# A change to a kernel

A Trainium2 kernel in raw Bass. Each change is traced through the code before it is run; then its result is given, and at the end why.

## The inputs

The reference program's inputs, by name, type and shape:

~~~text
x: float32 [3125, 128]
src: int32 [100000]
dst: int32 [100000]
edge_attr_64: float32 [100000, 64]
L0_gnn_W_self1: float32 [128, 128]
L0_gnn_W_neigh1: float32 [128, 128]
L0_gnn_b1: float32 [128]
L0_gnn_W_self2: float32 [128, 128]
L0_gnn_W_neigh2: float32 [128, 128]
L0_gnn_b2: float32 [128]
L1_gnn_W1: float32 [320, 128]
L1_gnn_b1: float32 [128]
L1_gnn_W2: float32 [128, 128]
L1_gnn_b2: float32 [128]
L1_gnn_Wn: float32 [128, 128]
L1_gnn_bn: float32 [128]
L1_gnn_gamma: float32 [128]
L1_gnn_beta: float32 [128]
L2_gnn_W: float32 [128, 128]
L2_gnn_b: float32 [128]
L2_gnn_gamma: float32 [128]
L2_gnn_beta: float32 [128]
L3_gnn_W: float32 [128, 128]
L3_gnn_b: float32 [128]
L3_gnn_gamma: float32 [128]
L3_gnn_beta: float32 [128]
L3_gnn_gin_eps: float32 [1]
~~~

## The kernel

This version passes the check below. Parts that the changes do not touch are left out, as marked.

~~~python
from contextlib import ExitStack
import concourse.bass as bass
from concourse import mybir
F32 = mybir.dt.float32
BF16 = mybir.dt.bfloat16
I32 = mybir.dt.int32
I16 = mybir.dt.int16
ALU = mybir.AluOpType
ACT = mybir.ActivationFunctionType
P = 128
N = 3125
E = 100000
D = 128
R = 64
EPS = 1e-5
NT = (N + P - 1) // P
NP = NT * P
TAIL = N - (NT - 1) * P
# ... lines 19 to 26 left out
CH = 4
CHUNKS = [(c, min(CH, NT - c)) for c in range(0, NT, CH)]
NFULL = NT // CH
PAIRS = NFULL // 2
NC = len(CHUNKS)
PAIR = [(k, min(2 * CH, NT - k)) for k in range(0, NT, 2 * CH)]
SLOTS = 4
EARLY = 5
# ... lines 35 to 42 left out
LATE = J * (NB + 1) + J * NB
# ... lines 44 to 47 left out
SCANS = 6
assert NC * 512 >= NP and NC < 8
def build(nc, t, out, x1_d, xa_d, xb_d, table_d, late_d):
    ctx = ExitStack()
    with ctx:
# ... lines 53 to 56 left out
        adj = sb("adj", [P, NT, NP], BF16)
        arena = sb("arena", [P, 13248], F32)
        late = sb("late", [P, LATE], F32)
# ... lines 60 to 62 left out
        w_a = sb("w_a", [P, D], F32)
        w_b = sb("w_b", [P, D], F32)
        w_c = sb("w_c", [P, D], F32)
        bias_b = sb("bias_b", [P, D], F32)
        gamma_b = sb("gamma_b", [P, D], F32)
        beta_b = sb("beta_b", [P, D], F32)
        ident_f = sb("ident_f", [P, P], F32)
# ... lines 70 to 72 left out
        dinv = sb("dinv", [P, NT], F32)
        std_deg = sb("std_deg", [P, NT], F32)
        stats = sb("stats", [P, CH * 2, 6], F32)
        mv = sb("mv", [P, 2 * CH, 2], F32)
        nbias = sb("nbias", [P, 2 * CH], F32)
        scaled = sb("scaled", [P, 2 * CH], F32)
        std = sb("std", [P, 2 * CH], F32)
        rstd = sb("rstd", [P, 2 * CH], F32)
        cols = sb("cols", [P, 8], F32)
# ... lines 82 to 85 left out
        parts = [arena[:, 1600 * q:1600 * (q + 1)].bitcast(BF16).rearrange("p (k d) -> p k d", d=D)
                 for q in range(3)]
        xn = arena[:, 4800:8000].rearrange("p (k d) -> p k d", d=D)
        self_t = arena[:, 8000:8512]
        agg_t = arena[:, 8512:9024]
# ... lines 91 to 120 left out
        def edge(a, n):
            return arena[:, a:a + n]
# ... lines 123 to 129 left out
        w_e = [edge(9280 + 128 * u, 128) for u in range(2)]
        oh_e = [edge(9536 + 96 * v, 96).rearrange("p (j w) -> p j w", j=J) for v in range(SLOTS)]
        def tiles(a, n):
            return arena[:, a:a + n * D].rearrange("p (k d) -> p k d", d=D)
        def thirds(a, n):
            return [arena[:, a + 64 * n * q:a + 64 * n * (q + 1)].bitcast(BF16).rearrange("p (k d) -> p k d", d=D)
                    for q in range(3)]
        up_node = [tiles(3776, CH)] * 6 + [tiles(3008, 1)]
# ... lines 138 to 145 stand in the diff
        def third(a):
            return a[:, :, :].rearrange("p s j -> p (s j)")[:, 0:CH * D].rearrange("p (j d) -> p j d", d=D)
# ... lines 148 to 153 stand in the diff
        g_agg = room[:, 2 * NP:3 * NP]
        g_x = room[:, 3 * NP:4 * NP].rearrange("p (k d) -> p k d", d=D)
        g0 = 4 * NP
# ... lines 157 to 161 left out
        ps = ctx.enter_context(nc.psum_tensor("ps", [P, 8, 512], F32))
        phase_ends = sem("phase_ends")
        loads = [sem(f"loads{i}") for i in range(10)]
        v_own = sem("v_own")
# ... lines 166 to 184 left out
        agg_ready = sem("agg_ready")
        self_ready = sem("self_ready")
        agg_out = sem("agg_out")
        self_out = sem("self_out")
        lin_ready = sem("lin_ready")
        lin_used = sem("lin_used")
        var_ready = sem("var_ready")
        std_ready = sem("std_ready")
        hi_ready = sem("hi_ready")
        res_ready = sem("res_ready")
        mid_ready = sem("mid_ready")
        low_ready = sem("low_ready")
        proj_t = sem("proj_t")
# ... lines 198 to 220 left out
        wt_ready = sem("wt_ready")
        eps_ready = sem("eps_ready")
        gin_ready = sem("gin_ready")
        gin_out = sem("gin_out")
# ... lines 225 to 227 left out
        norm_ready = sem("norm_ready")
        normed = sem("normed")
        xb_ready = sem("xb_ready")
        agg_zero = sem("agg_zero")
        xs_ready = sem("xs_ready")
# ... lines 233 to 242 left out
        gx_ready = sem("gx_ready")
# ... lines 244 to 250 left out
        def phase_end(eng, n):
            eng.drain().then_inc(phase_ends, 1)
            eng.wait_ge(phase_ends, 5 * n)
        def wait_from_one(eng, s, n):
            if not (isinstance(n, int) and n == 0):
                eng.wait_ge(s, n)
# ... lines 257 to 289 left out
        def blocks(eng, iteration):
            with eng.Fori(1, SEG0) as i:
                iteration(i)
            for c in range(EARLY):
                i0 = SEG0 + SEG * c
                iteration(i0, c, 0)
                iteration(i0 + 1, c, 1)
                with eng.Fori(i0 + 2, min(i0 + SEG, NB // SLOTS - 1)) as i:
# ... lines 298 to 306 stand in the diff
        class Count:
            def __init__(self, eng, s):
                self.eng, self.s, self.n = eng, s, 0
            def add(self, inst):
                self.n += 1
                inst.then_inc(self.s, 1)
            def wait(self):
                self.eng.wait_ge(self.s, self.n)
        def over(b, nt):
            return b[:, :].rearrange("p (a d) -> p a d", a=1).broadcast_to([P, nt, D])
        def x1_wait(eng, c):
            eng.wait_ge(x1_loaded[c > 0], 16 if c == 0 else 16 * (NC - 1))
        def bcast(v, n=P):
            return v.rearrange("(a d) -> a d", a=1).broadcast_to([n, v.shape[0]])
        def col(v):
            return v.rearrange("(d a) -> d a", a=1)
        ONES, X, H, MLP, X2, X3 = range(SCANS)
# ... lines 324 to 326 left out
        def scan(eng, s, tile, before=None, after=None):
            if before is not None:
                before()
            scan_end(eng, 2 * s + 1)
            tile(s, 0, P, True, False)
            with eng.Fori(1, ET - 1) as i:
                tile(s, i, P, False, False)
            tile(s, ET - 1, ETAIL, False, True)
            if after is not None:
                after()
            scan_end(eng, 2 * s + 2)
        def loaded(s):
# ... lines 339 to 345 left out
        def _(sp):
# ... lines 347 to 400 left out
            def store_table(rows, n):
                def store():
                    sp.dma_start(table_d[:, :].rearrange("(k p) d -> p k d", p=P), rows).then_inc(table_stored, 16)
                    sp.wait_ge(table_stored, 16 * n)
                return store
# ... lines 406 to 445 left out
            def for_update():
                sp.dma_start(w_a[:, :], t["L1_gnn_Wn"]).then_inc(update_loaded, 16)
                sp.dma_start(gamma_b[:, :], bcast(t["L1_gnn_gamma"])).then_inc(update_loaded, 16)
                sp.dma_start(beta_b[:, :], bcast(t["L1_gnn_beta"])).then_inc(update_loaded, 16)
# ... lines 450 to 461 left out
            with sp.Else():
# ... lines 463 to 465 left out
                sp.dma_start(w_b[:, :], bcast(t["L1_gnn_bn"])).then_inc(bn_loaded, 16)
                x1_rows(0)
                def iteration(i, c=None, r=None, u=None):
# ... lines 469 to 471 left out
                    if r == 1:
                        sp.wait_ge(xb_ready, c + 1)
                        x1_rows(c + 1)
                blocks(sp, iteration)
                b = bases(sp, base_regs, NB // SLOTS - 1)
# ... lines 477 to 509 stand in the diff
                if nt == 2 * CH:
                    sp.dma_start(out[k0 * P:(k0 + nt) * P, :].rearrange("(k p) d -> p k d", p=P),
                                 xn[:, k0:k0 + nt, :]).then_inc(out_stored, 16)
                else:
                    sp.dma_start(out[k0 * P:N, :], xn[0:TAIL, k0, :]).then_inc(out_stored, 16)
            sp.wait_ge(out_stored, 16 * len(PAIR))
        @block.gpsimd
        def _(pool):
# ... lines 518 to 521 left out
            g.wait()
# ... lines 523 to 534 left out
            def x_less_hi(c):
                k0, nt = CHUNKS[c]
                pool.wait_ge(hi_ready, c + 1)
                if c >= 2:
                    pool.wait_ge(low_ready, c - 1)
                pool.tensor_tensor(res[c % 2][:, 0:nt, :], xn[:, k0:k0 + nt, :], parts[0][:, k0:k0 + nt, :],
                                   ALU.subtract).then_inc(res_ready, 1)
# ... lines 542 to 552 left out
            def scan_tile(s, i, n, first, last):
# ... lines 554 to 568 left out
            flag = is_general(pool)
# ... lines 570 to 579 left out
            pool.drain().then_inc(phase_ends, 1)
            for u in range(2):
                pool.wait_ge(stored[0][u], 16 * len(stores(0, u)))
            def gather(i, v):
                passed(pool, idx_ready, i, v)
                passed(pool, z_ready, i, v, back=SLOTS)
                pool.sem_inc(gather_mark, 1)
# ... lines 587 to 598 left out
            phase_end(pool, 6)
            with pool.If_ne(flag, 0):
                pool.wait_ge(update_loaded, 48)
                for c, (k0, nt) in enumerate(CHUNKS):
                    x1_wait(pool, c)
# ... lines 604 to 612 stand in the diff
            pe.wait_ge(prep_ready, 1)
            pe.wait_ge(g_own, 9)
            n = 0
            for half in range(2):
                for a, v in enumerate((p_comb, p_lo, p_drel, p_src)):
# ... lines 618 to 628 left out
            def counts(i, q, b, all_before=False):
                v, h, bank = unit(q), q % 4 // 2, q % 4
# ... lines 631 to 640 left out
            def c1_sum(c, terms):
                k0, nt = CHUNKS[c]
                bank = c1_banks(c)[2]
# ... lines 644 to 783 left out
            def layer(call, linear, aggregate, peeled=0, begun=0):
                for i in range(peeled):
                    pair(call, linear, aggregate, i, begun)
                with pe.Fori(peeled, PAIRS) as i:
                    pair(call, linear, aggregate, i)
                k0, nt = CHUNKS[-1]
                aggregate(call, PAIRS, 0, k0 * P, nt)
                own_t(call, NFULL, nt)
                linear(call, NFULL, nt)
# ... lines 793 to 881 left out
            def update_tiles(c, some, bank, bias):
                if some[0] == 0:
                    if c == 0:
                        pe.wait_ge(update_loaded, 48)
                        pe.wait_ge(bn_loaded, 16)
                    if c < EARLY:
                        b = settled(c)
                        pe.wait_ge(win_added[b % SLOTS], b // SLOTS + 1)
                        pe.wait_ge(lin_used, 2 * NC + c)
                for j in some:
                    k = CHUNKS[c][0] + j
                    o = ps[:, bank, j * D:(j + 1) * D]
                    pe.matmul(o, agg_all[:, k * P:(k + 1) * P], w_a[:, :], start=True, stop=False)
                    last = pe.matmul(o, ident_f[:, :], bias[:, :], start=False, stop=True)
                if some[-1] == CHUNKS[c][1] - 1:
                    last.then_inc(lin_ready, 1)
# ... lines 898 to 932 left out
            def update(c):
                if c >= 4:
                    pe.wait_ge(lin_used, 2 * NC + c - 3)
                for j in range(CHUNKS[c][1]):
                    k = CHUNKS[c][0] + j
                    o = ps[:, 2 + c % 4, j * D:(j + 1) * D]
                    pe.matmul(o, agg_all[:, k * P:(k + 1) * P], w_a[:, :], start=True, stop=False)
                    last = pe.matmul(o, ident_f[:, :], bias_b[:, :], start=False, stop=True)
                last.then_inc(lin_ready, 1)
# ... lines 942 to 968 stand in the diff
                for c in range(NC):
                    update(c)
# ... lines 971 to 1000 stand in the diff
                pe.wait_ge(bn_relu, g + 1)
                if g >= 2:
                    pe.wait_ge(out_ready, g - 1)
                for j in range(nt):
                    k = k0 + j
                    o = ps[:, 2 * (g % 2) + j // CH, (j % CH) * D:(j % CH + 1) * D]
                    for q in range(3):
                        pe.matmul(o, ident_h[:, :], parts[q][:, k, :], start=(q == 0), stop=False)
# ... lines 1009 to 1011 left out
        def _(act):
# ... lines 1013 to 1017 left out
            for n in range(8):
                half, a = n // 4, n % 4
                dst = (comb, lo_h, drel_words, src_words)[a]
# ... lines 1021 to 1089 left out
            def split(call, scale=None):
                for c, (k0, nt) in enumerate(CHUNKS):
                    if scale is None:
                        act.activation(parts[0][:, k0:k0 + nt, :], xn[:, k0:k0 + nt, :], ACT.Copy).then_inc(hi_ready, 1)
                    else:
                        for k in range(k0, k0 + nt):
                            last = act.activation(parts[0][:, k, :], xn[:, k, :], ACT.Copy, scale=scale[:, k:k + 1])
                        last.then_inc(hi_ready, 1)
                for c, (k0, nt) in enumerate(CHUNKS):
                    act.wait_ge(res_ready, call * NC + c + 1)
                    act.activation(parts[1][:, k0:k0 + nt, :], res[c % 2][:, 0:nt, :], ACT.Copy).then_inc(mid_ready, 1)
            roots = [0]
            def root(nt, o=0):
                roots[0] += 1
                act.wait_ge(var_ready, roots[0])
                act.activation(std[:, o:o + nt], mv[:, o:o + nt, 1], ACT.Sqrt, bias=cols[:, 7:8]).then_inc(std_ready, 1)
            def self_chunks(call, read, n_read, scale=1.0, then=None):
                for c, (k0, nt) in enumerate(CHUNKS):
                    act.wait_ge(self_ready, call * NC + c + 1)
                    act.wait_ge(read, n_read + c)
                    act.activation(self_t[:, 0:nt * P], ps[:, 2, 0:nt * P], ACT.Copy, scale=scale).then_inc(self_out, 1)
                    if then is not None:
                        then(c, k0, nt)
# ... lines 1113 to 1122 left out
            def idle(s):
                scan_end(act, 2 * s + 1)
                scan_end(act, 2 * s + 2)
# ... lines 1126 to 1180 left out
            def norm_factors():
                norms[0] += 1
                act.wait_ge(norm_ready, norms[0])
            def up_norm_1(c):
                norm_factors()
                for j in range(CHUNKS[c][1]):
                    last = act.activation(up_node[c][:, j, :], up_node[c][:, j, :], ACT.Identity,
                                          scale=rstd[:, j:j + 1], bias=nbias[:, j:j + 1])
                last.then_inc(normed, 1)
            def up_norm_2(c):
                k0, nt = CHUNKS[c]
                norm_factors()
                for j in range(nt):
                    act.activation(xn[:, k0 + j, :], up_node[c][:, j, :], ACT.Identity,
                                   scale=rstd[:, CH + j:CH + j + 1], bias=nbias[:, CH + j:CH + j + 1])
                    last = act.activation(up_node[c][:, j, :], up_node[c][:, j, :], ACT.Identity,
                                          scale=scaled[:, j:j + 1], bias=scaled[:, CH + j:CH + j + 1])
# ... lines 1198 to 1205 left out
            before = roots[0]
# ... lines 1207 to 1233 left out
            def norm_1(c):
                norm_factors()
                for j in range(CHUNKS[c][1]):
                    last = act.activation(node3[c % 3][:, j, :], node3[c % 3][:, j, :], ACT.Identity,
                                          scale=rstd[:, j:j + 1], bias=nbias[:, j:j + 1])
                last.then_inc(normed, 1)
            def norm_2(c):
                k0, nt = CHUNKS[c]
                norm_factors()
                if c >= 3:
                    act.wait_ge(low_ready, 2 * NC + c - 2)
                for j in range(nt):
                    act.activation(res3[c % 3][:, j, :], node3[c % 3][:, j, :], ACT.Identity,
                                   scale=scaled[:, j:j + 1], bias=scaled[:, CH + j:CH + j + 1])
                    last = act.activation(xn[:, k0 + j, :], node3[c % 3][:, j, :], ACT.Identity,
                                          scale=rstd[:, CH + j:CH + j + 1], bias=nbias[:, CH + j:CH + j + 1])
                last.then_inc(xs_ready, 1)
                act.wait_ge(xs_ready, c + 1)
                act.activation(parts[0][:, k0:k0 + nt, :], res3[c % 3][:, 0:nt, :], ACT.Copy).then_inc(hi_ready, 1)
            def mid(c):
# ... lines 1254 to 1259 stand in the diff
                    root(n)
            def weight():
                act.wait_ge(proj_t, 2 * NC + 1)
                act.activation(w_c[:, :], ps[:, 7, 0:P], ACT.Copy).then_inc(wt_ready, 1)
            with act.If_ne(flag, 0):
                for n in range(NC + 2):
                    if n < NC:
                        root(CHUNKS[n][1])
                    if n - 1 in range(NC):
                        root(CHUNKS[n - 1][1], CH)
# ... lines 1270 to 1273 left out
                    if n >= 2:
                        mid(n - 2)
# ... lines 1276 to 1309 stand in the diff
                               bias=cols[:, 6:7], scale=cols[:, 5:6]).then_inc(bn_relu, 1)
            for k0, nt in PAIR:
                root(nt)
        @block.vector
        def _(dve):
            own = Count(dve, v_own)
            dve.memset(cols[:, 7:8], EPS)
            dve.memset(cols[:, 6:7], 0.0).then_inc(zero_ready, 1)
# ... lines 1318 to 1327 left out
            own.wait()
# ... lines 1329 to 1335 left out
            own.wait()
            dve.scalar_tensor_tensor(out=p_comb[0:GRP, :], in0=hi_i[0:GRP, :], scalar=float(WIN_A),
                                     in1=p_rel[0:GRP, :], op0=ALU.mult, op1=ALU.add).then_inc(prep_ready, 1)
# ... lines 1339 to 1341 left out
            own.wait()
# ... lines 1343 to 1485 left out
            def sums_out(s):
                def leave():
                    dve.wait_ge(hot_used, (s + 1) * ET)
                    dst = agg_all if s == MLP else g_agg
                    for c, (k0, nt) in enumerate(CHUNKS):
                        dve.tensor_copy(dst[:, k0 * P:(k0 + nt) * P], ps[:, c, 0:nt * P])
                return leave
# ... lines 1493 to 1580 left out
            def statistics(c, o, rows):
                nt = CHUNKS[c][1]
                for j in range(nt):
                    own.add(dve.bn_stats(stats[:, o + j, :], rows[:, j, :]))
                own.wait()
                for j in range(nt):
                    last = dve.bn_aggr(mv[:, o + j, :], stats[:, o + j, :])
                last.then_inc(var_ready, 1)
                roots[0] += 1
                asked[c, o] = roots[0]
# ... lines 1591 to 1606 left out
            def up_residual(c, bank):
                nt = CHUNKS[c][1]
                dve.wait_ge(x1_loaded[0], 16 * (c + 1))
                dve.wait_ge(lin_ready, 2 * NC + c + 1)
                if c > 0:
                    dve.wait_ge(low_ready, 2 * NC + c)
                dve.scalar_tensor_tensor(out=up_node[c], in0=bank_of(bank, nt), scalar=0.0, in1=up_x1[c],
                                         op0=ALU.max, op1=ALU.add).then_inc(lin_used, 1)
                dve.wait_ge(lin_used, 2 * NC + c + 1)
                own.add(dve.tensor_tensor(up_x1[c], up_x1[c], over(beta_b, nt), ALU.add))
                statistics(c, 0, up_node[c])
# ... lines 1618 to 1695 left out
            def residual(c):
# ... lines 1697 to 1699 left out
                if c >= 3:
                    dve.wait_ge(hi_ready, 2 * NC + c - 2)
                dve.scalar_tensor_tensor(out=node3[c % 3][:, 0:nt, :], in0=bank(2 + c % 4, nt), scalar=0.0,
                                         in1=x1[c], op0=ALU.max, op1=ALU.add).then_inc(lin_used, 1)
                dve.wait_ge(lin_used, 2 * NC + c + 1)
                statistics(c, 0, node3[c % 3])
            def residual_2(c):
                nt = CHUNKS[c][1]
                dve.wait_ge(normed, c + 1)
                dve.wait_ge(xb_ready, c + 1)
                for op, b in ((ALU.mult, over(gamma_b, nt)), (ALU.add, x1[c])):
                    own.add(dve.tensor_tensor(node3[c % 3][:, 0:nt, :], node3[c % 3][:, 0:nt, :], b, op))
                    own.wait()
                statistics(c, CH, node3[c % 3])
            def less_hi(c):
                k0, nt = CHUNKS[c]
                dve.wait_ge(hi_ready, 2 * NC + c + 1)
                dve.tensor_tensor(res3[c % 3][:, 0:nt, :], res3[c % 3][:, 0:nt, :], parts[0][:, k0:k0 + nt, :],
                                  ALU.subtract).then_inc(res_ready, 1)
            def less_mid(c):
                k0, nt = CHUNKS[c]
                dve.wait_ge(mid_ready, 2 * NC + c + 1)
                dve.tensor_tensor(parts[2][:, k0:k0 + nt, :], res3[c % 3][:, 0:nt, :], parts[1][:, k0:k0 + nt, :],
                                  ALU.subtract).then_inc(low_ready, 1)
            def scaled_rows():
                for k in range(NT):
                    last = dve.tensor_scalar(g_x[:, k, :], xn[:, k, :], dinv[:, k:k + 1], None, ALU.mult)
                last.then_inc(gx_ready, 1)
            def add_self(call, c, read, n_read):
                nt = CHUNKS[c][1]
                n = call * NC + c
                dve.wait_ge(agg_ready, n + 1)
                dve.wait_ge(read, n_read + c)
# ... lines 1733 to 1745 stand in the diff
                for j in range(nt):
                    last = dve.scalar_tensor_tensor(out=rows[:, CH * (c % 2) + j, :], in0=ps[:, 4, j * D:(j + 1) * D],
                                                    scalar=dinv[:, k0 + j:k0 + j + 1], in1=bias_b[:, :],
                                                    op0=ALU.mult, op1=ALU.add)
                last.then_inc(lin_used, 1)
            def gcn_norms(c, nt, rows):
                k0 = CHUNKS[c][0]
                some = rows[:, CH * (c % 2):CH * (c % 2) + nt, :]
                dve.wait_ge(lin_used, 3 * NC + c + (nt + CH - 1) // CH)
                layernorm(some, some, nt)
                affine(some, nt)
# ... lines 1757 to 1762 stand in the diff
                    while added[0] < min(c + 1 + ahead, NC):
                        add(added[0])
                        added[0] += 1
                    gcn_nodes(c, rows)
                for c in range(0, NC - 3, 2):
                    nodes(c)
                    nodes(c + 1)
                    gcn_norms(c, 2 * CH, rows)
                nodes(NC - 3)
                nodes(NC - 2)
                gcn_norms(NC - 3, CH, rows)
                nodes(NC - 1)
                gcn_norms(NC - 2, CH, rows)
                gcn_norms(NC - 1, CHUNKS[-1][1], rows)
            with dve.If_ne(flag, 0):
# ... lines 1778 to 1783 left out
                            factors(c, 0 if c == n else CH)
                        else:
                            stage(c)
# ... lines 1787 to 1827 stand in the diff
            own.add(dve.reciprocal(rstd[:, 0:1], std[:, 0:1]))
            own.wait()
            own.add(dve.tensor_tensor(cols[:, 5:6], rstd[:, 0:1], cols[:, 1:2], ALU.mult))
            own.wait()
            own.add(dve.tensor_tensor(rstd[:, 1:2], cols[:, 5:6], mv[:, 0, 0:1], ALU.mult))
            own.wait()
            dve.tensor_tensor(cols[:, 6:7], cols[:, 2:3], rstd[:, 1:2], ALU.subtract)
            phase_end(dve, 8)
            dve.tensor_scalar(ident_h[:, :], ident_h[:, :], 2.0, None, ALU.mult).then_inc(twice_ready, 1)
# ... lines 1837 to 1864 left out
~~~

## The check

Each version is built for the chip and then run in the instruction-level simulator with its race detector on. The run must end, and the outputs must be finite and agree with the reference within bounds. A version can fail by a data race, a semaphore race, a deadlock, NaN or inf, wrong values, a read of memory that it has not written, or a refusal by the build. The simulator fills memory that was never written with NaN and refuses most reads of bytes that still belong to an earlier tile.

## Change 1, to the kernel above

~~~diff
--- before.py
+++ after.py
@@ -138,8 +138,6 @@
         up_x1 = [tiles(4288, CH)] * 6 + [tiles(3136, 1)]
         up_parts = [thirds(8512, CH)] * 5 + [thirds(2048, CH), thirds(2816, 1)]
         acc = arena[:, 10048:13248]
-        sum_t = [edge(1024 + 512 * u, 512) for u in range(2)]
-        tail_node = tiles(0, 2 * CH)
         res = [arena[:, a:a + 512].rearrange("p (j d) -> p j d", d=D) for a in (8000, 8512)]
         x1 = {c: arena[:, 1600 + 512 * u:1600 + 512 * u + CHUNKS[c][1] * D].rearrange("p (k d) -> p k d", d=D)
               for u, c in enumerate((0, 2, 4, 1, 3, 5, 6))}
@@ -148,6 +146,8 @@
         node3 = [node[:, 0:CH, :], node[:, CH:2 * CH, :], third(drel)]
         res3 = res + [third(src_idx).bitcast(F32)]
         agg_all = arena[:, 4800:8000]
+        eps_i = late[:, 0:P]
+        node2 = [late[:, P + 512 * u:P + 512 * (u + 1)].rearrange("p (j d) -> p j d", d=D) for u in range(2)]
         room = adj[:, :, :].rearrange("p k n -> p (k n)").bitcast(F32)
         g_hot = room[:, 0:NP]
         g_iota = room[:, NP:2 * NP]
@@ -298,9 +298,12 @@
                     iteration(i, c, 2, i - (i0 + 2))
         def late_sums(c):
             return [u for u in range(NC) if c >= EARLY or (c == EARLY - 1 and u >= NB // SLOTS - 1 - (SEG0 + SEG * c) - 2)]
-        def tail_sources(u):
-            return [(c, j) for c in range(EARLY - 1, NC) if u in late_sums(c) for j in range(CHUNKS[c][1])]
-        SUM_BANK = (0, 1, 5)
+        WEIGHTS = 2 * NC
+        ROOTS = 2 * NC - 10
+        OWN_MORE = 39
+        def dst_bank(u):
+            return ps[:, u, :] if u < NC - 1 else ps[:, 7, P:2 * P]
+        WEIGHT_T = (ps[:, 4, 0:P], ps[:, 2, 0:P])
         SUMS_DONE = NC * EARLY - len(late_sums(EARLY - 1)) + 1
         def sum_bank(call, c):
             return 6 if (call, c) == (2, 2) else c % 2
@@ -477,33 +480,46 @@
                 for v in range(SLOTS):
                     edge_loads(NB // SLOTS - 1, v, b[v], last=(v == SLOTS - 1))
             phase_end(sp, 6)
+            def l2_rows():
+                sp.dma_start(bias_b[:, :], bcast(t["L2_gnn_b"])).then_inc(loads[8], 16)
+            def l2_affine():
+                sp.dma_start(gamma_b[:, :], bcast(t["L2_gnn_gamma"])).then_inc(loads[8], 16)
+                sp.dma_start(beta_b[:, :], bcast(t["L2_gnn_beta"])).then_inc(loads[8], 16)
+            def l3_columns():
+                sp.dma_start(cols[:, 0:1], col(t["L3_gnn_b"])).then_inc(loads[9], 16)
+                sp.dma_start(cols[:, 1:2], col(t["L3_gnn_gamma"])).then_inc(loads[9], 16)
+                sp.dma_start(cols[:, 2:3], col(t["L3_gnn_beta"])).then_inc(loads[9], 16)
+                sp.dma_start(cols[:, 3:4], bcast(t["L3_gnn_gin_eps"])).then_inc(loads[9], 16)
+            def l3_weight():
+                sp.dma_start(w_b[:, :], t["L3_gnn_W"]).then_inc(loads[9], 16)
+            def store_scaled():
+                sp.wait_ge(gx_ready, 1)
+                store_table(g_x, 2)()
             with sp.If_ne(flag, 0):
                 sp.dma_start(bias_b[:, :], bcast(t["L1_gnn_bn"])).then_inc(bn_loaded, 16)
                 for c, (k0, nt) in enumerate(CHUNKS):
                     sp.dma_start(x1[c], x1_d[k0 * P:(k0 + nt) * P, :].rearrange("(k p) d -> p k d", p=P)
                                  ).then_inc(x1_loaded[c > 0], 16)
                 sp.dma_start(w_b[:, :], t["L2_gnn_W"]).then_inc(loads[7], 16)
+                sp.wait_ge(low_ready, 3 * NC)
+                l2_rows()
+                l2_affine()
+                scan(sp, X2, scan_tile, before=store_scaled)
+                phase_end(sp, 7)
+                l3_weight()
+                l3_columns()
+                scan(sp, X3, scan_tile, before=store_table(xn, 3))
             with sp.Else():
                 x1_rows(NC - 1)
+                l2_rows()
+                l3_columns()
                 sp.wait_ge(lin_ready, 3 * NC)
                 sp.dma_start(w_b[:, :], t["L2_gnn_W"]).then_inc(loads[7], 16)
-            sp.wait_ge(low_ready, 3 * NC)
-            sp.dma_start(bias_b[:, :], bcast(t["L2_gnn_b"])).then_inc(loads[8], 16)
-            sp.dma_start(gamma_b[:, :], bcast(t["L2_gnn_gamma"])).then_inc(loads[8], 16)
-            sp.dma_start(beta_b[:, :], bcast(t["L2_gnn_beta"])).then_inc(loads[8], 16)
-            def store_scaled():
-                sp.wait_ge(gx_ready, 1)
-                store_table(g_x, 2)()
-            with sp.If_ne(flag, 0):
-                scan(sp, X2, scan_tile, before=store_scaled)
-            phase_end(sp, 7)
-            sp.dma_start(w_b[:, :], t["L3_gnn_W"]).then_inc(loads[9], 16)
-            sp.dma_start(cols[:, 0:1], col(t["L3_gnn_b"])).then_inc(loads[9], 16)
-            sp.dma_start(cols[:, 1:2], col(t["L3_gnn_gamma"])).then_inc(loads[9], 16)
-            sp.dma_start(cols[:, 2:3], col(t["L3_gnn_beta"])).then_inc(loads[9], 16)
-            sp.dma_start(cols[:, 3:4], bcast(t["L3_gnn_gin_eps"])).then_inc(loads[9], 16)
-            with sp.If_ne(flag, 0):
-                scan(sp, X3, scan_tile, before=store_table(xn, 3))
+                sp.wait_ge(proj_t, WEIGHTS + 1)
+                l3_weight()
+                sp.wait_ge(xb_ready, NC)
+                l2_affine()
+                sp.sem_inc(phase_ends, 1)
             phase_end(sp, 8)
             for g, (k0, nt) in enumerate(PAIR):
                 sp.wait_ge(out_ready, g + 1)
@@ -604,9 +620,15 @@
                     pool.wait_ge(lin_used, 2 * NC + c + 1)
                     pool.tensor_tensor(x1[c], x1[c], over(beta_b, nt), ALU.add).then_inc(xb_ready, 1)
                 scan(pool, X2, scan_tile)
-            phase_end(pool, 7)
-            with pool.If_ne(flag, 0):
+                phase_end(pool, 7)
                 scan(pool, X3, scan_tile)
+            with pool.Else():
+                pool.wait_ge(loads[8], 48)
+                for c, (k0, nt) in enumerate(CHUNKS):
+                    pool.wait_ge(xs_ready, c + 1)
+                    pool.tensor_tensor(xn[:, k0:k0 + nt, :], xn[:, k0:k0 + nt, :], over(beta_b, nt), ALU.add
+                                       ).then_inc(xb_ready, 1)
+                pool.sem_inc(phase_ends, 1)
             phase_end(pool, 8)
         @block.tensor
         def _(pe):
@@ -942,27 +964,52 @@
             def transposed_weight(loaded, n):
                 pe.wait_ge(loaded, n)
                 pe.transpose(ps[:, 7, 0:P], w_b[:, :], ident_f[:, :]).then_inc(proj_t, 1)
-            def gcn(call, c, nt, sums_t=agg_t):
+            def gcn(call, c, nt, sums_t=agg_t, bank=4):
                 pe.wait_ge(wt_ready, 1)
                 pe.wait_ge(lin_used, lin_base[call] + c)
                 pe.wait_ge(agg_out, call * NC + c + 1)
                 for j in range(nt):
-                    last = pe.matmul(ps[:, 4, j * D:(j + 1) * D], sums_t[:, j * P:(j + 1) * P], w_c[:, :],
+                    last = pe.matmul(ps[:, bank, j * D:(j + 1) * D], sums_t[:, j * P:(j + 1) * P], w_c[:, :],
                                      start=True, stop=True)
                 last.then_inc(lin_ready, 1)
-            def gcn_sums(u):
-                if u >= len(SUM_BANK):
-                    pe.wait_ge(agg_out, 2 * NC + u - len(SUM_BANK) + 1)
-                bank, (k0, nt) = SUM_BANK[u % len(SUM_BANK)], CHUNKS[u]
-                src = tail_sources(u)
-                for c, j in src:
-                    if u == 0 and j == 0:
-                        pe.wait_ge(low_ready, 2 * NC + c + 1)
+            def gin(call, c, nt):
+                pe.wait_ge(wt_ready, 2)
+                wait_from_one(pe, gin_out, c)
+                pe.wait_ge(agg_out, call * NC + c + 1)
+                pe.matmul(ps[:, 4, 0:nt * P], w_c[:, :], agg_t[:, 0:nt * P], start=True, stop=True
+                          ).then_inc(gin_ready, 1)
+            def weight_t(loaded, n, v):
+                pe.wait_ge(loaded, n)
+                pe.transpose(WEIGHT_T[v], w_b[:, :], ident_f[:, :]).then_inc(proj_t, 1)
+            def l2_terms(c, u, first, last):
+                k0, nt = CHUNKS[u]
+                for j in range(CHUNKS[c][1]):
                     for q in range(3):
-                        last = pe.matmul(ps[:, bank, 0:nt * P], up_parts[c][q][:, j, :],
-                                         adj[:, CHUNKS[c][0] + j, k0 * P:(k0 + nt) * P],
-                                         start=((c, j, q) == (*src[0], 0)), stop=((c, j, q) == (*src[-1], 2)))
-                last.then_inc(agg_ready, 1)
+                        mm = pe.matmul(dst_bank(u), up_parts[c][q][:, j, :],
+                                       adj[:, CHUNKS[c][0] + j, k0 * P:(k0 + nt) * P],
+                                       start=(first and j == 0 and q == 0),
+                                       stop=(last and j == CHUNKS[c][1] - 1 and q == 2))
+                if last:
+                    mm.then_inc(agg_ready, 1)
+            def l2_linear(u):
+                gcn(2, u, CHUNKS[u][1], acc[:, CHUNKS[u][0] * P:(CHUNKS[u][0] + CHUNKS[u][1]) * P], bank=6)
+            def l3_terms(c, u):
+                k0, nt = CHUNKS[u]
+                for j in range(CHUNKS[c][1]):
+                    k = CHUNKS[c][0] + j
+                    for q in range(3):
+                        last = pe.matmul(dst_bank(u), parts[q][:, k, :], adj[:, k, k0 * P:(k0 + nt) * P],
+                                         start=((k, q) == (0, 0)), stop=((k, q) == (NT - 1, 2) and u < NC - 1))
+                    if u == c:
+                        last = pe.matmul(dst_bank(u)[:, j * P:(j + 1) * P], xn[:, k, :], eps_i,
+                                         start=False, stop=(k == NT - 1))
+                if c == NC - 1:
+                    last.then_inc(agg_ready, 1)
+            def l3_linear(u):
+                w = CHUNKS[u][1] * P
+                pe.wait_ge(agg_out, 3 * NC + u + 1)
+                pe.matmul(dst_bank(u), w_a[:, :], acc[:, CHUNKS[u][0] * P:CHUNKS[u][0] * P + w], start=True, stop=True
+                          ).then_inc(gin_ready, 1)
             with pe.If_ne(flag, 0):
                 pe.wait_ge(update_loaded, 48)
                 pe.wait_ge(bn_loaded, 16)
@@ -971,30 +1018,47 @@
                 transposed_weight(loads[7], 16)
                 scan(pe, X2, scan_tile)
                 layer(2, gcn, summed, peeled=2)
-            with pe.Else():
-                for c, bank in ((NC - 2, 2), (NC - 1, 3)):
-                    update_tiles(c, range(CHUNKS[c][1]), bank, w_b)
-                transposed_weight(loads[7], 16)
-                gcn_sums(0)
-                gcn_sums(1)
-                for u in range(NC):
-                    gcn(2, u, CHUNKS[u][1], sum_t[u % 2])
-                    if u + 2 < NC:
-                        gcn_sums(u + 2)
-                pe.sem_inc(self_ready, NC)
-            phase_end(pe, 7)
-            transposed_weight(loads[9], 80)
-            def gin(call, c, nt):
-                pe.wait_ge(wt_ready, 2)
-                wait_from_one(pe, gin_out, c)
-                pe.wait_ge(agg_out, call * NC + c + 1)
-                pe.matmul(ps[:, 4, 0:nt * P], w_c[:, :], agg_t[:, 0:nt * P], start=True, stop=True
-                          ).then_inc(gin_ready, 1)
-            with pe.If_ne(flag, 0):
+                phase_end(pe, 7)
+                transposed_weight(loads[9], 80)
                 scan(pe, X3, scan_tile)
                 layer(3, gin, summed, peeled=1)
             with pe.Else():
-                layer(3, gin, aggregate, peeled=1)
+                for c, bank in ((NC - 2, 6), (NC - 1, 3)):
+                    update_tiles(c, range(CHUNKS[c][1]), bank, w_b)
+                behind = late_sums(EARLY - 1)
+                for u in behind:
+                    l2_terms(EARLY - 1, u, True, False)
+                weight_t(loads[7], 16, 0)
+                weight_t(loads[9], 80, 1)
+                pe.wait_ge(low_ready, 2 * NC + NC - 1)
+                for u in range(NC):
+                    if u == 2:
+                        pe.wait_ge(wt_ready, 2)
+                    if u == 3:
+                        pe.wait_ge(lin_used, 3 * NC)
+                    l2_terms(NC - 2, u, u not in behind, False)
+                pe.wait_ge(low_ready, 3 * NC)
+                for u in range(NC):
+                    l2_terms(NC - 1, u, False, True)
+                l2_linear(0)
+                l2_linear(1)
+                pe.wait_ge(eps_ready, 1)
+                for c in range(NC - 2):
+                    pe.wait_ge(low_ready, 3 * NC + c + 1)
+                    for u in range(NC):
+                        if c == 0:
+                            pe.wait_ge(agg_out, 2 * NC + u + 1)
+                        l3_terms(c, u)
+                    l2_linear(c + 2)
+                pe.wait_ge(low_ready, 4 * NC)
+                pe.wait_ge(wt_ready, 2)
+                for u in range(NC):
+                    for c in (NC - 2, NC - 1):
+                        l3_terms(c, u)
+                    if u:
+                        l3_linear(u - 1)
+                l3_linear(NC - 1)
+                pe.sem_inc(phase_ends, 1)
             phase_end(pe, 8)
             pe.wait_ge(twice_ready, 1)
             for g, (k0, nt) in enumerate(PAIR):
@@ -1254,6 +1318,10 @@
                 k0, nt = CHUNKS[c]
                 act.wait_ge(res_ready, 2 * NC + c + 1)
                 act.activation(parts[1][:, k0:k0 + nt, :], res3[c % 3][:, 0:nt, :], ACT.Copy).then_inc(mid_ready, 1)
+            def gin_chunk(c, k0, nt):
+                act.wait_ge(gin_ready, c + 1)
+                act.activation(agg_all[:, k0 * P:(k0 + nt) * P], ps[:, 4, 0:nt * P], ACT.Identity,
+                               bias=cols[:, 0:1]).then_inc(gin_out, 1)
             def two_roots(c, k0, nt):
                 for n in {NC - 2: (CH,), NC - 1: (CH, nt)}.get(c, (2 * CH,) if c % 2 else ()):
                     root(n)
@@ -1276,34 +1344,62 @@
                 weight()
                 idle(X2)
                 self_chunks(2, agg_out, 2 * NC, then=two_roots)
+                phase_end(act, 7)
+                split(3)
+                act.wait_ge(proj_t, WEIGHTS + 2)
+                act.activation(w_c[:, :], ps[:, 7, 0:P], ACT.Copy).then_inc(wt_ready, 1)
+                act.wait_ge(eps_ready, 1)
+                idle(X3)
+                self_chunks(3, agg_out, 3 * NC, scale=cols[:, 4:5], then=gin_chunk)
+                act.sem_inc(std_ready, ROOTS)
+                roots[0] += ROOTS
+                root(1)
             after = roots[0]
             roots[0], norms[0] = early
+            def turned(dst, v):
+                act.wait_ge(proj_t, WEIGHTS + 1 + v)
+                act.activation(dst[:, :], WEIGHT_T[v], ACT.Copy).then_inc(wt_ready, 1)
+            def l2_hi(c):
+                k0, nt = CHUNKS[c]
+                norm_factors()
+                for j in range(nt):
+                    last = act.activation(parts[0][:, k0 + j, :], node2[c % 2][:, j, :], ACT.Identity,
+                                          scale=rstd[:, CH + j:CH + j + 1], bias=nbias[:, CH + j:CH + j + 1])
+                last.then_inc(hi_ready, 1)
+            def l2_mid(c):
+                k0, nt = CHUNKS[c]
+                act.wait_ge(res_ready, 3 * NC + c + 1)
+                act.activation(parts[1][:, k0:k0 + nt, :], res[c % 2][:, 0:nt, :], ACT.Copy).then_inc(mid_ready, 1)
+            def gin_rows(u):
+                k0, nt = CHUNKS[u]
+                act.wait_ge(gin_ready, u + 1)
+                act.activation(agg_all[:, k0 * P:(k0 + nt) * P], dst_bank(u), ACT.Identity,
+                               bias=cols[:, 0:1]).then_inc(gin_out, 1)
             with act.Else():
                 for c in range(EARLY, NC):
                     nt = CHUNKS[c][1]
                     root(nt)
                     up_norm_1(c)
+                    if c == EARLY:
+                        turned(w_c, 0)
                     root(nt, CH)
                     up_norm_2(c)
                     up_mid(c)
-                weight()
-                act.sem_inc(self_out, NC)
+                    if c == EARLY:
+                        turned(w_a, 1)
+                act.wait_ge(loads[9], 80)
+                act.activation(eps_i, ident_f[:, :], ACT.Copy, scale=cols[:, 3:4]).then_inc(eps_ready, 1)
+                act.wait_ge(agg_ready, 3 * NC)
                 for c, (k0, nt) in enumerate(CHUNKS):
-                    two_roots(c, k0, nt)
+                    root(nt)
+                    root(nt, CH)
+                    l2_hi(c)
+                    l2_mid(c)
+                for u in range(NC):
+                    gin_rows(u)
+                root(1)
+                act.sem_inc(phase_ends, 1)
             assert roots[0] == after
-            phase_end(act, 7)
-            split(3)
-            act.wait_ge(proj_t, 2 * NC + 2)
-            act.activation(w_c[:, :], ps[:, 7, 0:P], ACT.Copy).then_inc(wt_ready, 1)
-            act.wait_ge(eps_ready, 1)
-            with act.If_ne(flag, 0):
-                idle(X3)
-            def gin_chunk(c, k0, nt):
-                act.wait_ge(gin_ready, c + 1)
-                act.activation(agg_all[:, k0 * P:(k0 + nt) * P], ps[:, 4, 0:nt * P], ACT.Identity,
-                               bias=cols[:, 0:1]).then_inc(gin_out, 1)
-            self_chunks(3, agg_out, 3 * NC, scale=cols[:, 4:5], then=gin_chunk)
-            root(1)
             phase_end(act, 8)
             for k0, nt in PAIR:
                 act.activation(agg_all[:, k0 * P:(k0 + nt) * P], agg_all[:, k0 * P:(k0 + nt) * P], ACT.Relu,
@@ -1733,13 +1829,6 @@
                 dve.wait_ge(self_out, n + 1)
                 dve.tensor_tensor(agg_t[:, 0:nt * P], ps[:, sum_bank(call, c), 0:nt * P], self_t[:, 0:nt * P], ALU.add
                                   ).then_inc(agg_out, 1)
-            def add_partials(c):
-                nt = CHUNKS[c][1]
-                dve.wait_ge(agg_ready, 2 * NC + c + 1)
-                if c >= 2:
-                    dve.wait_ge(lin_ready, 3 * NC + c - 1)
-                dve.tensor_tensor(sum_t[c % 2][:, 0:nt * P], ps[:, SUM_BANK[c % len(SUM_BANK)], 0:nt * P],
-                                  acc[:, c * CH * P:c * CH * P + nt * P], ALU.add).then_inc(agg_out, 1)
             def gcn_nodes(c, rows):
                 k0, nt = CHUNKS[c]
                 dve.wait_ge(lin_ready, 3 * NC + c + 1)
@@ -1757,6 +1846,11 @@
                 own.add(dve.tensor_tensor(some, some, xn[:, k0:k0 + nt, :], ALU.add))
                 own.wait()
                 layernorm(some, xn[:, k0:k0 + nt, :], nt)
+            def zt_stats(c):
+                k0, nt = CHUNKS[c]
+                dve.wait_ge(gin_out, c + 1)
+                w = nt * P if nt == CH else TAIL
+                own.add(dve.bn_stats(stats[:, c, :], agg_all[:, k0 * P:k0 * P + w]))
             def gcn_all(add, rows, ahead):
                 added = [0]
                 def nodes(c):
@@ -1787,41 +1881,116 @@
                 scan(dve, X2, scan_tile, before=scaled_rows, after=sums_out(X2))
                 dve.wait_ge(loads[8], 48)
                 gcn_all(lambda c: add_self(2, c, lin_ready, 3 * NC), node, 0)
-                dve.sem_inc(v_own, NT)
-                own.n += NT
+                phase_end(dve, 7)
+                dve.wait_ge(loads[9], 80)
+                dve.tensor_scalar(cols[:, 4:5], cols[:, 3:4], 1.0, None, ALU.add).then_inc(eps_ready, 1)
+                split(3)
+                scan(dve, X3, scan_tile, after=sums_out(X3))
+                for c in range(NC):
+                    add_self(3, c, gin_ready, 0)
+                    zt_stats(c)
+                own.wait()
+                dve.sem_inc(var_ready, ROOTS)
+                roots[0] += ROOTS
+                dve.sem_inc(v_own, OWN_MORE)
+                own.n += OWN_MORE
             after = (own.n, roots[0])
             own.n, roots[0] = early
+            def add_sums(u):
+                k0, nt = CHUNKS[u]
+                a = acc[:, k0 * P:(k0 + nt) * P]
+                dve.wait_ge(agg_ready, 2 * NC + u + 1)
+                dve.tensor_tensor(a, dst_bank(u), a, ALU.add).then_inc(agg_out, 1)
+            def l2_nodes(c):
+                k0, nt = CHUNKS[c]
+                dve.wait_ge(lin_ready, 3 * NC + c + 1)
+                for j in range(nt):
+                    last = dve.scalar_tensor_tensor(out=node2[c % 2][:, j, :], in0=ps[:, 6, j * D:(j + 1) * D],
+                                                    scalar=dinv[:, k0 + j:k0 + j + 1], in1=bias_b[:, :],
+                                                    op0=ALU.mult, op1=ALU.add)
+                last.then_inc(lin_used, 1)
+                dve.wait_ge(lin_used, 3 * NC + c + 1)
+            def l2_affine(c):
+                k0, nt = CHUNKS[c]
+                rows = node2[c % 2]
+                for j in range(nt):
+                    own.add(dve.scalar_tensor_tensor(out=rows[:, j, :], in0=rows[:, j, :], scalar=mv[:, j, 0:1],
+                                                     in1=gamma_b[:, :], op0=ALU.subtract, op1=ALU.mult))
+                dve.wait_ge(std_ready, asked[c, 0])
+                own.add(dve.reciprocal(rstd[:, 0:nt], std[:, 0:nt]))
+                dve.wait_ge(xb_ready, NC + c + 1)
+                own.wait()
+                for j in range(nt):
+                    own.add(dve.scalar_tensor_tensor(out=rows[:, j, :], in0=rows[:, j, :], scalar=rstd[:, j:j + 1],
+                                                     in1=xn[:, k0 + j, :], op0=ALU.mult, op1=ALU.add))
+                own.wait()
+            def l2_factors(c):
+                nt = CHUNKS[c][1]
+                dve.wait_ge(std_ready, asked[c, CH])
+                own.add(dve.reciprocal(rstd[:, CH:CH + nt], std[:, CH:CH + nt]))
+                own.wait()
+                dve.scalar_tensor_tensor(out=nbias[:, CH:CH + nt], in0=mv[:, CH:CH + nt, 0], scalar=-1.0,
+                                         in1=rstd[:, CH:CH + nt], op0=ALU.mult, op1=ALU.mult).then_inc(norm_ready, 1)
+            def l2_rows(c):
+                k0, nt = CHUNKS[c]
+                for j in range(nt):
+                    own.add(dve.tensor_scalar(xn[:, k0 + j, :], node2[c % 2][:, j, :], mv[:, CH + j, 0:1],
+                                              rstd[:, CH + j:CH + j + 1], ALU.subtract, ALU.mult))
+            def l2_less_hi(c):
+                k0, nt = CHUNKS[c]
+                dve.wait_ge(hi_ready, 3 * NC + c + 1)
+                own.wait()
+                dve.tensor_tensor(res[c % 2][:, 0:nt, :], xn[:, k0:k0 + nt, :], parts[0][:, k0:k0 + nt, :],
+                                  ALU.subtract).then_inc(res_ready, 1)
+            def l2_low(c):
+                k0, nt = CHUNKS[c]
+                dve.wait_ge(mid_ready, 3 * NC + c + 1)
+                dve.tensor_tensor(parts[2][:, k0:k0 + nt, :], res[c % 2][:, 0:nt, :], parts[1][:, k0:k0 + nt, :],
+                                  ALU.subtract).then_inc(low_ready, 1)
+            def l3_out(u):
+                k0, nt = CHUNKS[u]
+                dve.wait_ge(agg_ready, 3 * NC + u + 1)
+                dve.tensor_copy(acc[:, k0 * P:(k0 + nt) * P], dst_bank(u)).then_inc(agg_out, 1)
             with dve.Else():
                 dve.wait_ge(part_added, SUMS_DONE)
-                for c in range(EARLY, NC):
+                for c, b in ((EARLY, 6), (EARLY + 1, 3)):
                     loops(c)
-                    up_residual(c, 2 + c - EARLY)
+                    up_residual(c, b)
                     factors(c, 0)
                     up_residual_2(c)
                     factors(c, CH)
                     up_less_hi(c)
                     up_low(c)
                 dve.wait_ge(loads[8], 48)
-                gcn_all(add_partials, tail_node, 1)
-            assert (own.n, roots[0]) == after
-            phase_end(dve, 7)
-            dve.wait_ge(loads[9], 80)
-            with dve.If_ne(flag, 0):
-                dve.tensor_scalar(cols[:, 4:5], cols[:, 3:4], 1.0, None, ALU.add).then_inc(eps_ready, 1)
-            with dve.Else():
-                dve.tensor_copy(cols[:, 4:5], cols[:, 3:4]).then_inc(eps_ready, 1)
-            split(3)
-            with dve.If_ne(flag, 0):
-                scan(dve, X3, scan_tile, after=sums_out(X3))
-            def zt_stats(c):
-                k0, nt = CHUNKS[c]
-                dve.wait_ge(gin_out, c + 1)
-                w = nt * P if nt == CH else TAIL
-                own.add(dve.bn_stats(stats[:, c, :], agg_all[:, k0 * P:k0 * P + w]))
-            for c in range(NC):
-                add_self(3, c, gin_ready, 0)
-                zt_stats(c)
-            own.wait()
+                add_sums(0)
+                add_sums(1)
+                for c in range(NC):
+                    l2_nodes(c)
+                    statistics(c, 0, node2[c % 2])
+                    l2_affine(c)
+                    statistics(c, CH, node2[c % 2])
+                    if c == 0:
+                        add_sums(2)
+                    l2_factors(c)
+                    l2_rows(c)
+                    if c == 0:
+                        add_sums(3)
+                    l2_less_hi(c)
+                    if c == 0:
+                        add_sums(4)
+                    l2_low(c)
+                    if c == 0:
+                        add_sums(5)
+                        add_sums(6)
+                dve.wait_ge(loads[9], 80)
+                for u in range(NC):
+                    l3_out(u)
+                    if u:
+                        zt_stats(u - 1)
+                zt_stats(NC - 1)
+                own.wait()
+                dve.sem_inc(phase_ends, 1)
+            assert (own.n, roots[0]) == after, (own.n, roots[0], after)
             dve.bn_aggr(mv[:, 0, :], stats[:, 0:NC, :]).then_inc(var_ready, 1)
             roots[0] += 1
             dve.wait_ge(std_ready, roots[0])
~~~

### Trace

**Step 1. Hunks in order.**
- Lines 138–153: drops `sum_t` and `tail_node`; adds `eps_i` (late words 0–127) and `node2` (late words 128–1151).
- Line 298: drops `tail_sources` and `SUM_BANK`; adds `WEIGHTS`=14, `ROOTS`=4, `OWN_MORE`=39, `dst_bank` (banks 0–5, and bank 7 columns 128–255) and `WEIGHT_T` (banks 4 and 2).
- SP: loads of bias_b, gamma_b, beta_b, cols and w_b are split per branch; one `phase_ends` increment replaces phase 7 in Else.
- Pool: Else adds beta_b into xn and raises xb_ready.
- PE: Else gets `l2_terms`, `l2_linear` (bank 6), `l3_terms` and `l3_linear`.
- ACT: Else gets `turned`, eps_i, `l2_hi`, `l2_mid` and `gin_rows`.
- DVE: Else gets `add_sums`, `l2_nodes`, `l2_affine`, `l2_factors`, `l2_rows`, `l2_less_hi`, `l2_low` and `l3_out`.

**Step 2. Build assertions.** NT=25, NC=7, EARLY=5. For ACT, the general branch's two_roots calls root twice per entry: chunks 1, 3 and 5 give one entry each and chunk 6 gives two, so 10 roots. From a common base: 14+10+4+1=29. Else: 10 early, 4 for chunks 5 and 6, 14 for L2, and 1, again 29.
DVE's own count in new L2 is 5nt+2 per chunk, 125+14=139. The gcn_all it replaces, with hidden layernorm and affine bodies, appears to give 125 over five groups. The old difference was NT=25, and 125+39=25+139. That agrees, with the hidden bodies noted.

**Step 3. phase_ends.** Can phase 8 pass early? Each engine adds one plain increment and one drain increment, and the threshold is 40. Reaching it needs all ten increments beyond 30. Phase 6 at 30 is reached by all five engines before any raises a later one. No early release.

**Step 4. SP loads and w_b.** `sp.wait_ge(lin_ready, 3 * NC)` protects w_b as the L1 bias. L2_W then gives loads[7]=16; `proj_t` 15 protects it before L3_W. loads[9] totals 16+64=80 and loads[8] totals 16+32=48; each consumer waits for the full sum. The gamma and beta overwrite waits for `xb_ready` NC. Its fast-path increment is in left-out lines, as is the fast-path `xs_ready` increment.
Can ACT and PE deadlock here? ACT in chunk 5 waits for proj_t 15 and 16; PE raises them after updates 5 and 6, which carry no wait for c>=EARLY, and after the two loads. SP needs nothing from ACT for those loads. It progresses.

**Step 5. PSUM.** Updates use bank 6 (chunk 5) and bank 3 (chunk 6); DVE names `((EARLY, 6), (EARLY + 1, 3))`, which matches. Bank 2 is rewritten after wt_ready 2, bank 3 after lin_used 21, and bank 4 later than both. `l2_linear(0)` in bank 6 waits for lin_used 21, and linear u waits for 21+u, so nodes u-1 has read the bank. The contents of `behind` and the banks of the hidden loop are left out, so their overlap cannot be decided.

**Step 6. L2 to L3 on PE.** At c=0, u=0 waits for agg_out 15 and u=6 for 21. DVE does add_sums 0 and 1 first, 2, 3 and 4 before `l2_low(0)`, then 5 and 6. Every agg_ready up to 21 was issued earlier by PE, so no cycle forms. At c=4, `l2_linear(6)` is the last. `l3_terms` starts at k=0, q=0 and adds the eps matmul when u==c; for u=6 the group stops on that matmul at k=24. `l3_linear(u-1)` follows the terms of u and waits for agg_out 21+u, matching `l3_out(u-1)`. DVE issues l3_out(1) before zt_stats(0), so no wait closes a circle.

**Step 7. Memory reuse.** xn and agg_all share 4800–7999. `gin_rows(0)` may overwrite chunk 0 while PE works on chunk 5 terms, but `xn[:, k, :]` is then read only for k≥20. `gin_rows(5)` follows l3_linear(5), which follows u=6. parts overlay up_parts[5] and [6] (2048–3007); ACT waits `agg_ready, 3 * NC` before l2_hi, so those reads are complete. eps_i has ident_f and cols[3], covered by loads[9]=80. w_a is overwritten after proj_t 16, after both updates read it.

**Step 8. DVE dependent pairs.** `l2_nodes` ends with `dve.wait_ge(lin_used, 3 * NC + c + 1)`, so bn_stats sees the rows. In `statistics`, own.wait() stands between bn_stats and bn_aggr. The last bn_aggr only does `last.then_inc(var_ready, 1)`; nothing in statistics waits for it.
Next comes `l2_affine(c)`. Its first instructions are `scalar=mv[:, j, 0:1]` with `ALU.subtract`. For c=0, bn_aggr writes mv[:,0..3], then four row instructions read mv[:,0..3]. For c=6 (nt=1), bn_aggr of mv[:,0] is directly followed by the read of mv[:,0,0:1].
Is there a wait between them? `dve.wait_ge(std_ready, asked[c, 0])`, which would imply var_ready through ACT's root, stands after these reads. `own.wait()` is later still, and own does not count bn_aggr. Nothing orders the write of mv before this read.
Does engine order suffice? The Trainium skill's VectorE page says the DRAIN does not make same-engine read-after-write safe, and that a [P,1] statistic taken as the next operation's scalar is read stale. An intervening operation removed it in its measurement, but chunk 6 has none. This is an unordered write and read.

**Step 9. The remaining DVE pairs.** `l2_factors` waits for std_ready asked[c, CH] before mv, and own.wait() before rstd. `l2_rows` reads mv under that wait, and rstd after own.wait(). `l2_less_hi` has own.wait() before xn. The second loop of l2_affine follows own.wait() and xb_ready 7+c+1. These are ordered; the mean read in l2_affine stands alone.

**Step 10. Weighing.** Counts, deadlock order and aliases hold on the printed lines; bank use in the hidden loop stays open. The certain fault is the mv read in l2_affine, on every schedule of the fast branch from chunk 0. The race detector is expected to report it before any output is compared.

Verdict before the run: it fails with a data race (chance of passing: 8 in 100).

### Result

The version failed with a data race.

~~~text
RaceCondition: Single-core race (core 0)
READ(mv) without proper synchronization with prior op WRITE(mv) which is DVE instruction #2461, but this READ is only synchronized with DVE instructions through #2460.
Prior Instruction I-20729 : DVE BNStatsAggregate wait:S[v_own]>=245 out=[dt.float32@mv_set:[[16, 128], [1, 2]]] in=[dt.float32@stats_set:[[48, 128], [1, 6]]] 
Current Instruction I-20733 : DVE TensorScalarPtr out=[dt.float32@late_set+128:[[1572, 128], [1, 128]]] in=[dt.float32@late_set+128:[[1572, 128], [1, 128]], dt.float32@mv_set:[[16, 128], [1, 1]], dt.float32@gamma_b_set:[[128, 128], [1, 128]]] op0=AluOpType.subtract reverse0=False op1=AluOpType.mult reverse1=False apply_transpose=False is_tensor_scalar_addr=False is_scalar_tensor_tensor=True is_tensor_tensor_scan=False negate_second_output=False  update:S[v_own]++1
~~~

## Trying a fix

Step 8 found this fault: writer I-20729 is `bn_aggr` on `mv`, DVE #2461, and reader I-20733 is the first row subtraction in `l2_affine`, ordered only through #2460. A wait on `var_ready` must precede that loop; `l2_factors` and `l2_rows` already follow `std_ready`.

~~~diff
--- before.py
+++ after.py
@@ -1914,4 +1914,5 @@
                 k0, nt = CHUNKS[c]
                 rows = node2[c % 2]
+                dve.wait_ge(var_ready, asked[c, 0])
                 for j in range(nt):
                     own.add(dve.scalar_tensor_tensor(out=rows[:, j, :], in0=rows[:, j, :], scalar=mv[:, j, 0:1],
~~~

The last `bn_aggr` of each chunk raises `var_ready` to `asked[c, 0]`, the same count that `root` awaits, so all means are written before the subtraction. The wait needs only an earlier DVE instruction, adds no count to `own` and cannot close a cycle. The main risk is a second fault hidden so far: bank use around `behind`, or the `xs_ready` and `xb_ready` counts in left-out lines. Chance of passing: 77 in 100.

The patched version passed the check.

The passing run confirms that the added wait closes the reported race; the patched version was not run on a chip. It cures the fault: the row subtractions now follow the aggregates' own increment. The forecast's "must" was too strict, since moving the `std_ready` wait above the loop would also order the read. The subtraction may still overlap the square root, since the `std_ready` wait keeps its place, and no part of the change is given up. The hidden second fault feared in the forecast did not show under this check.

## Why change 1 failed

No semaphore wait covered the write of `mv` before a later VectorE operation took it as a scalar; the Trainium skill's VectorE page warns that engine order does not make such a read safe. The wait may be on the writer's own increment or on one that follows it, such as `std_ready`. Before the change, `gcn_norms` normalised through `layernorm`, whose body is left out, so how it ordered its reads is not shown. Chunk 0 has three operations between aggregate and read; chunk 6 has none, so a chip would likely use a stale mean there (not run).

The trace in hindsight. Step 8 decided it, naming the `mv` pair, the late `std_ready` wait and the one-tile case. Recounted, these hold: 14+10+4+1=29 roots against 10+4+14+1=29; 5·25+14=139; loads[9] 16+64=80; agg_out 15 to 21. That the build reached the simulator settles the assertion of step 2, which rested on the left-out `layernorm` and `affine` bodies. Step 4 rested on unseen fast-path increments, and step 5 left open which banks the hidden loop uses; the patched version passes with only the added wait, so those doubts raise nothing under this check. The trace named no second fault, and none showed. The printed `l2_factors` shows a safe form, waiting on `std_ready` before it touches `mv`.

To carry over. When a VectorE operation reads what an earlier VectorE operation wrote, such as a fresh statistic taken as its per-partition scalar, check that a semaphore wait or an explicit drain covering the write comes first, the wait on the writer's own increment or on one that follows it, because VectorE program order does not cover that read; look especially at the one-tile chunk, where no other operation stands between.
